# A change to a kernel

A Trainium2 kernel in Tile for eight cores. Each change is traced through the code before it is run; then its result is given, and at the end why.

## The inputs

From the reference program:

~~~python
kernel_name = 'mk_seq_postln_d1_jaxref_r8_15ba76'
_drawn_inputs = setup_float32
def setup_float32(seed: int=0):
    np.random.seed(seed)
    _w = jnp.asarray
    def _L0_attn_setup():
        import jax, jax.numpy as jnp
        import numpy as np
        D_MODEL = 256
        N_HEADS = 16
        SEQ_LEN = 256
        BATCH = 2
        BIAS_MAX = 8.0
        def alibi_bias(n_heads, seq_len, dtype):
            pos = jnp.arange(1 - seq_len, 1, dtype=dtype)
            m = jnp.arange(1, n_heads + 1, dtype=dtype) * (BIAS_MAX / n_heads)
            slopes = 1.0 / 2.0 ** m
            return pos[None, :] * slopes[:, None]
        key = jax.random.key(0)
        k1, k2, k3 = jax.random.split(key, 3)
        s = 1.0 / np.sqrt(D_MODEL)
        x = jax.random.normal(k1, (BATCH, SEQ_LEN, D_MODEL), dtype=jnp.float32)
        Wqkv = jax.random.normal(k2, (3 * D_MODEL, D_MODEL), dtype=jnp.float32) * s
        b_qkv = jnp.zeros((3 * D_MODEL,), dtype=jnp.float32)
        Wout = jax.random.normal(k3, (D_MODEL, D_MODEL), dtype=jnp.float32) * s
        b_out = jnp.zeros((D_MODEL,), dtype=jnp.float32)
        return {'x': x, 'Wqkv': Wqkv, 'b_qkv': b_qkv, 'Wout': Wout, 'b_out': b_out}
    _L0_attn_in = _L0_attn_setup()
    def _L0_ffn_setup():
        import jax, jax.numpy as jnp
        import numpy as np
        TOP_K = 8
        key = jax.random.key(0)
        k0, k1, k2, k3, k4 = jax.random.split(key, 5)
        B, S, H = (1, 128, 256)
        E, I = (64, 96)
        return {'hidden_states': jax.random.normal(k0, (B, S, H), dtype=jnp.float32), 'gate_w': jax.random.normal(k1, (E, H), dtype=jnp.float32) * 0.02, 'w1': jax.random.normal(k2, (E, H, I), dtype=jnp.float32) * 0.02, 'w3': jax.random.normal(k3, (E, H, I), dtype=jnp.float32) * 0.02, 'w2': jax.random.normal(k4, (E, I, H), dtype=jnp.float32) * 0.02}
    _L0_ffn_in = _L0_ffn_setup()
    _d = {'L0_attn_x': _L0_attn_in['x'], 'L0_attn_Wqkv': _L0_attn_in['Wqkv'], 'L0_attn_b_qkv': _L0_attn_in['b_qkv'], 'L0_attn_Wout': _L0_attn_in['Wout'], 'L0_attn_b_out': _L0_attn_in['b_out'], 'L0_ffn_gate_w': _L0_ffn_in['gate_w'], 'L0_ffn_w1': _L0_ffn_in['w1'], 'L0_ffn_w3': _L0_ffn_in['w3'], 'L0_ffn_w2': _L0_ffn_in['w2']}
    _x0 = _d['L0_attn_x']
    _d['L0_attn_x'] = jax.random.normal(jax.random.fold_in(jax.random.key(0), 1), (2, 512, 256), dtype=_x0.dtype)
    del _x0
    return _d
def setup_float32(seed=0):
    import zlib
    import numpy as np
    out = dict(_drawn_inputs(seed))
    spreads = {'L0_attn_b_qkv': (0.0, 0.1), 'L0_attn_b_out': (0.0, 0.1)}
    factors = {'L0_ffn_gate_w': 8.0, 'L0_ffn_w1': 8.0, 'L0_ffn_w3': 8.0, 'L0_ffn_w2': 8.0}
    for name, (base, spread) in spreads.items():
        noise = np.random.default_rng([zlib.crc32(name.encode()), seed]).standard_normal(out[name].shape)
        drawn = base * np.exp(spread * noise) if base else spread * noise
        out[name] = jnp.asarray(drawn.astype(out[name].dtype))
    for name, factor in factors.items():
        out[name] = (out[name] * factor).astype(out[name].dtype)
    return out
def setup_inputs():
    return {k: jnp.asarray(v).astype(jnp.bfloat16) for k, v in setup_float32(0).items()}
~~~

## The kernel

This version passes the check below.

~~~python
from contextlib import ExitStack
import numpy as np
import ml_dtypes
from concourse import mybir
import concourse.bass as bass
from concourse.masks import make_identity
AF = mybir.ActivationFunctionType
ALU = mybir.AluOpType
AX = mybir.AxisListType
BF = mybir.dt.bfloat16
F32 = mybir.dt.float32
I32 = mybir.dt.int32
GROUPS = [list(range(8))]
BHEADS = 8
LIM = 67.0
STEP = 8.0
PIECES = [(0, 3), (1, 2)]
BLK = [[(0, 0, 64, 0), (1, 64, 32, 32), (2, 96, 32, 32), (3, 128, 32, 32)], [(0, 0, 64, 0), (1, 64, 64, 0), (2, 128, 32, 32)]]
DIAG = [[0, 128], [64, 128]]
DEN_MIN = float(np.exp(-64.0))
def input_shard_spec():
    r8 = ("core_a", "core_b", "hbm")
    return {
        "L0_attn_x": ("core_a", None, None),
        "L0_ffn_w1": (r8, None, None),
        "L0_ffn_w3": (r8, None, None),
        "L0_ffn_w2": (r8, None, None),
    }
def _consts():
    bf = ml_dtypes.bfloat16
    slopes = 2.0 ** (-0.5 * (np.arange(16) + 1))
    ident = np.eye(128, dtype=np.float32)
    al = np.zeros((128, 512), np.float32)
    k = np.arange(512)
    for rg in range(4):
        for r, row in enumerate([k % 128, k % 128, k - k % 128, k - k % 128, np.ones(512), np.ones(512)]):
            al[32 * rg + r] = row
    vw = np.ones((128, 4, 16), np.float32)
    for h in range(BHEADS, 16):
        for kt in range(4):
            vw[:, kt, h] = np.exp(slopes[h] * (128 * kt + np.arange(128) - 256))
    p = np.arange(128)
    mp = np.stack([0.25 * ((p // 16) % 2 == 0), 0.25 * ((p // 16) % 2 == 1)], axis=1)
    hind = (p[:, None] // 16 == np.arange(8)[None, :]).astype(np.float32)
    thr = np.tile((4 * (LIM + STEP * np.arange(8))) ** 2, (128, 1))
    stp = np.full((128, 8), -STEP)
    stp[:, 7] = -1e30
    first = np.concatenate([ident, mp, hind, thr, stp, vw.reshape(128, 64)], axis=1).astype(bf)
    perj = np.zeros((4, 128, 384), np.float32)
    slow = np.zeros((4, 128, 1024), np.float32)
    for j in range(4):
        ar = np.zeros((128, 4, 128), np.float32)
        pos = np.concatenate([128 * t + j + 4 * np.arange(32) for t in PIECES[0] + PIECES[1]])
        for h in range(16):
            m, rg, pr = h // 8, (h % 8) // 2, h % 2
            s = slopes[h]
            shi = float(np.float32(s).astype(bf))
            slo = float(np.float32(s - shi).astype(bf))
            off = -s * (pos if h < BHEADS else np.full(128, 256))
            ohi = off.astype(np.float32).astype(bf).astype(np.float64)
            olo = off - ohi
            for r, v in enumerate([shi, slo, shi, slo, ohi, olo]):
                ar[32 * rg + r, 2 * m + pr, :] = v
        mask = (p[:, None] <= j + 4 * np.arange(32)[None, :]).astype(np.float32)
        neg = np.tile(-1e30 * (1 - mask.T), (4, 1))
        perj[j] = np.concatenate([ar[:, 0:2].reshape(128, 256), neg], axis=1)
        for pc in range(2):
            pp = pos[64 * pc + p % 64]
            slow[j, :, 512 * pc:512 * pc + 512] = np.where(k[None, :] > pp[:, None], -1e30, k[None, :] - 256.0)
    shi = np.stack([slopes[2 * i + p // 64] for i in range(8)], axis=1)
    slo = shi - shi.astype(np.float32).astype(bf).astype(np.float64)
    slow = np.concatenate([slow, np.tile(np.concatenate([shi, slo, (1 / vw).reshape(128, 64)], axis=1), (4, 1, 1))], axis=2)
    selx = np.zeros((128, 2, 128), np.float32)
    for i in range(4):
        for e in range(8):
            selx[32 * i + e, e // 4] = p // 32 == e % 4
    perm = ident.reshape(128, 4, 32)[:, PIECES[0] + PIECES[1], :].reshape(128, 128)
    return first, np.concatenate([al, perm], axis=1).astype(bf), perj.astype(bf), slow.astype(bf), selx.reshape(128, 256).astype(bf)
def kernel(tc, ins, outs):
    nc = tc.nc
    x = ins["L0_attn_x"]
    wqkv = ins["L0_attn_Wqkv"]
    bqkv = ins["L0_attn_b_qkv"]
    wout = ins["L0_attn_Wout"]
    bout = ins["L0_attn_b_out"]
    gw = ins["L0_ffn_gate_w"]
    w1, w3, w2 = ins["L0_ffn_w1"], ins["L0_ffn_w3"], ins["L0_ffn_w2"]
    out = outs[0]
    c_first, c_al, c_perj, c_slow, c_selx = _consts()
    d_first = nc.inline_tensor(c_first, name="c_first")
    d_al = nc.inline_tensor(c_al, name="c_al")
    d_perj = nc.inline_tensor(c_perj, name="c_perj")
    d_slow = nc.inline_tensor(c_slow, name="c_slow")
    d_selx = nc.inline_tensor(c_selx, name="c_selx")
    ET = mybir.EngineType
    with tc.manual_schedule(engines={ET.PE, ET.Activation, ET.DVE, ET.Pool}), tc.sbuf_pool(name="sb", bufs=1) as sb, tc.sbuf_pool(name="wk", bufs=3) as wk, \
            ExitStack() as tc_stack, ExitStack() as phase:
        psm = tc_stack.enter_context(tc.psum_pool(name="psm", bufs=4))
        pst = phase.enter_context(tc.psum_pool(name="pst", bufs=2))
        def big(shape, dt, name):
            return pst.tile(shape, dt, name=name, tag="big")
        def small(shape, dt, name):
            return psm.tile(shape, dt, name=name, tag="small")
        cst = sb.tile([128, 218], BF, name="cst")
        ident = cst[:, 0:128]
        hind = cst[:, 130:138]
        thr, stp = cst[:, 138:146], cst[:, 146:154]
        vw = cst[:, 154:218].rearrange("p (t h) -> p t h", t=4)
        al = sb.tile([128, 640], BF, name="al")
        wq = sb.tile([128, 6, 256], BF, name="wq")
        xs = sb.tile([128, 4, 256], BF, name="xs")
        xq = sb.tile([128, 256], BF, name="xq")
        cj = sb.tile([128, 384], BF, name="cj")
        ar = cj[:, 0:256].rearrange("p (a c) -> p a c", a=2)
        neg = cj[:, 256:384]
        brow = sb.tile([4, 128], BF, name="brow")
        bvrow = sb.tile([2, 128], BF, name="bvrow")
        wo = sb.tile([128, 2, 256], BF, name="wo")
        bo = sb.tile([128, 256], BF, name="bo")
        gws = sb.tile([64, 256], BF, name="gws")
        w1s = sb.tile([128, 2, 768], BF, name="w1s")
        w3s = sb.tile([128, 2, 768], BF, name="w3s")
        w1p = sb.tile([128, 2, 768], BF, name="w1p")
        w3p = sb.tile([128, 2, 768], BF, name="w3p")
        w2s = sb.tile([128, 6, 256], BF, name="w2s")
        selx = sb.tile([128, 2, 128], BF, name="selx")
        zw = sb.tile([128, 512], BF, name="zw")
        warm = sb.tile([128, 1], F32, name="warm")
        nc.vector.memset(zw[:], 0.0)
        nc.vector.memset(warm[:], 0.0)
        idg = sb.tile([128, 128], BF, name="idg")
        make_identity(nc, idg[:])
        nc.sync.dma_start(out=xs[:], in_=x[0, :, :].rearrange("(a p) f -> p a f", p=128))
        nc.scalar.dma_start(out=wq[:, 2:4, :], in_=wqkv[256:512, :].rearrange("(a p) f -> p a f", p=128))
        nc.scalar.dma_start(out=cst[:], in_=d_first[:, :])
        pid = nc.sync.partition_id()
        j = nc.sync.snap(pid % 4)
        nc.scalar.dma_start(out=wq[:, 0:2, :], in_=wqkv[0:256, :].rearrange("(a p) f -> p a f", p=128))
        nc.sync.dma_start(out=xq[:], in_=x[0, :, :].rearrange("(p j) f -> p j f", j=4)[:, bass.ds(j, 1), :].rearrange("p j f -> p (j f)"))
        nc.sync.dma_start(out=brow[:], in_=bqkv[0:512].rearrange("(a p) -> a p", p=128))
        nc.sync.dma_start(out=al[:], in_=d_al[:, :])
        nc.sync.dma_start(out=cj[:], in_=d_perj[bass.ds(j, 1), :, :].rearrange("o p f -> p (o f)"))
        nc.sync.dma_start(out=wq[:, 4:6, :], in_=wqkv[512:768, :].rearrange("(a p) f -> p a f", p=128))
        nc.scalar.activation(warm[:], warm[:], AF.Exp)
        nc.sync.dma_start(out=wo[:], in_=wout[:, :].rearrange("(a p) f -> p a f", p=128))
        for pr in range(2):
            nc.sync.dma_start(out=bvrow[pr:pr + 1, :].rearrange("o (h d) -> o h d", h=8),
                              in_=bqkv[512:768].rearrange("(o h r d) -> r o h d", o=1, r=2, d=16)[pr])
        nc.sync.dma_start(out=bo[:], in_=bout[:].rearrange("(o f) -> o f", o=1).broadcast_to([128, 256]))
        nc.sync.dma_start(out=gws[:], in_=gw[:, :])
        for kt in range(2):
            nc.sync.dma_start(out=w1s[:, kt, :].rearrange("p (e i) -> p e i", e=8),
                              in_=w1[:, kt * 128:kt * 128 + 128, :].rearrange("e p i -> p e i"))
            nc.sync.dma_start(out=w3s[:, kt, :].rearrange("p (e i) -> p e i", e=8),
                              in_=w3[:, kt * 128:kt * 128 + 128, :].rearrange("e p i -> p e i"))
        nc.sync.dma_start(out=selx[:], in_=d_selx[:, :].rearrange("p (a f) -> p a f", a=2))
        slow = sb.tile([128, 1104], BF, name="slow")
        for mt in range(6):
            hf, b = mt // 3, mt % 3
            nc.sync.dma_start(out=w2s[:, mt, :], in_=w2[4 * hf:4 * hf + 4, 32 * b:32 * b + 32, :])
        nc.sync.dma_start(out=slow[:], in_=d_slow[bass.ds(j, 1), :, :].rearrange("o p f -> p (o f)"))
        wT = sb.tile([128, 2, 768], BF, name="wT")
        xT = sb.tile([128, 2, 512], BF, name="xT")
        xqT = sb.tile([128, 2, 128], BF, name="xqT")
        woP = sb.tile([128, 2, 256], BF, name="woP")
        woX = sb.tile([128, 2, 2, 128], BF, name="woX")
        gwT = sb.tile([128, 2, 64], BF, name="gwT")
        bias = sb.tile([128, 4], F32, name="bias")
        bv = sb.tile([128, 2], F32, name="bv")
        mpf = sb.tile([128, 2], F32, name="mpf")
        va = sb.tile([128, 4, 16, 17], BF, name="va")
        ones = sb.tile([128, 128], BF, name="ones")
        lnc = sb.tile([128, 2], F32, name="lnc")
        cwx = sb.tile([128, 8, 4, 32], BF, name="cwx")
        nc.gpsimd.memset(ones[:], 1.0)
        nc.gpsimd.memset(lnc[:, 0:1], 1e-5)
        nc.gpsimd.memset(lnc[:, 1:2], -0.5)
        nc.gpsimd.tensor_copy(mpf[:], cst[:, 128:130])
        nc.gpsimd.tensor_copy(va[:, :, :, 16:17], vw.unsqueeze(3))
        nc.gpsimd.memset(cwx[:], 0.0)
        wp = small([128, 512], F32, "wp")
        def spin(k, n=512):
            for i in range(k):
                nc.tensor.matmul(wp[:, 0:n], lhsT=zw[:, 0:128], rhs=zw[:, 0:n], start=True, stop=True)
        spin(5)
        def wsec(sec):
            t = small([128, 2, 256], BF, "wtp")
            for kt in range(2):
                for a in range(2):
                    nc.tensor.transpose(t[:, kt, a * 128:a * 128 + 128], wq[:, 2 * sec + a, kt * 128:kt * 128 + 128], idg[:])
            return t
        nc.gpsimd.tensor_copy(woX[:].rearrange("p a r (h d) -> p a r h d", h=8), wo[:].rearrange("p a (h r d) -> p a r h d", r=2, d=16))
        qf = sb.tile([128, 2, 128], BF, name="qf")
        qm = sb.tile([128, 2, 2, 128], BF, name="qm")
        qs = sb.tile([128, 2, 128], BF, name="qs")
        ks = sb.tile([128, 2, 512], BF, name="ks")
        kT = sb.tile([128, 2, 512], BF, name="kT")
        nq = sb.tile([128, 1], BF, name="nq")
        nq1 = sb.tile([1, 1], BF, name="nq1")
        rq = sb.tile([128, 8], F32, name="rq")
        nk = sb.tile([128, 1], F32, name="nk")
        nk2 = sb.tile([128, 1], F32, name="nk2")
        viol = sb.tile([128, 8], BF, name="viol")
        okx = sb.tile([128, 8], F32, name="okx")
        shf = sb.tile([128, 1], F32, name="shf")
        tx = [small([128, 512], BF, "xtp") for kt in range(2)]
        for kt in range(2):
            for a in range(4):
                nc.tensor.transpose(tx[kt][:, a * 128:a * 128 + 128], xs[:, a, kt * 128:kt * 128 + 128], idg[:])
        nc.scalar.activation(xT[:, 0, :], tx[0][:], AF.Copy)
        nc.vector.tensor_copy(xT[:, 1, :], tx[1][:])
        tk = wsec(1)
        nc.vector.tensor_copy(wT[:, :, 256:512], tk[:])
        tq = wsec(0)
        nc.scalar.activation(wT[:, :, 0:256], tq[:], AF.Copy)
        ts2 = small([128, 512], BF, "tsm")
        for kt in range(2):
            nc.tensor.transpose(ts2[:, kt * 128:kt * 128 + 128], xq[:, kt * 128:kt * 128 + 128], idg[:])
        nc.tensor.transpose(ts2[:, 256:260], brow[:, :], cst[0:4, 0:4])
        ts4 = ts2[:, 0:256].rearrange("p (a t q) -> p a t q", a=2, t=4)
        xq4 = xqT[:].rearrange("p a (t q) -> p a t q", t=4)
        nc.vector.tensor_copy(xq4[:, :, 0:2, :], ts4[:, :, 0::3, :])
        nc.vector.tensor_copy(xq4[:, :, 2:4, :], ts4[:, :, 1:3, :])
        nc.vector.tensor_copy(bias[:], ts2[:, 256:260])
        kp = [big([128, 2, 512], F32, "kp")[:, 0, :] for m in range(2)]
        qp = small([128, 2, 128], F32, "qp")
        def kproj(m):
            for kt in range(2):
                nc.tensor.matmul(kp[m], lhsT=wT[:, kt, 256 + m * 128:256 + m * 128 + 128], rhs=xT[:, kt, :], start=kt == 0, stop=kt == 1)
            nc.scalar.activation(kT[:, m, :], kp[m], AF.Identity, bias=bias[:, 2 + m:3 + m])
        kproj(0)
        for m in range(2):
            for kt in range(2):
                nc.tensor.matmul(qp[:, m, :], lhsT=wT[:, kt, m * 128:m * 128 + 128], rhs=xqT[:, kt, :], start=m + kt == 0, stop=kt == 1,
                                 skip_group_check=True)
        kproj(1)
        nc.vector.tensor_tensor(qf[:], qp[:], bias[:, 0:2].unsqueeze(2).broadcast_to([128, 2, 128]), ALU.add)
        nc.vector.tensor_tensor(qs[:], qf[:], qf[:], ALU.mult)
        for pr in range(2):
            nc.scalar.activation(qm[:, :, pr, :], qf[:], AF.Copy, scale=mpf[:, pr:pr + 1])
        tw = small([128, 2, 256], BF, "wtp")
        for pr in range(2):
            for a in range(2):
                nc.tensor.transpose(tw[:, pr, a * 128:a * 128 + 128], woX[:, a, pr, :], ident)
        np_ = small([128, 512], F32, "nrm")
        for m in range(2):
            nc.tensor.matmul(np_[:, 8 * m:8 * m + 8], lhsT=qs[:, m, :], rhs=hind, start=True, stop=True)
        nc.vector.tensor_tensor(ks[:, 0, :], kT[:, 0, :], kT[:, 0, :], ALU.mult)
        nc.vector.tensor_reduce(nq[:], np_[:, 0:16], AX.X, ALU.max)
        tv = wsec(2)
        nc.scalar.activation(wT[:, :, 512:768], tv[:], AF.Copy)
        nc.scalar.activation(woP[:], tw[:], AF.Copy)
        nc.tensor.matmul(np_[0:1, 16:144], lhsT=nq[:], rhs=ident, start=True, stop=True)
        nc.vector.tensor_tensor(ks[:, 1, :], kT[:, 1, :], kT[:, 1, :], ALU.mult)
        nc.vector.tensor_reduce(nq1[:], np_[0:1, 16:144], AX.X, ALU.max)
        np2 = small([128, 512], F32, "nrm")
        for m in range(2):
            for t in range(4):
                nc.tensor.matmul(np2[:, 32 * m + 8 * t:32 * m + 8 * t + 8], lhsT=ks[:, m, t * 128:t * 128 + 128], rhs=hind, start=True, stop=True)
        nc.tensor.matmul(np_[:, 144:145], lhsT=ones[0:1, :], rhs=nq1[:], start=True, stop=True)
        nc.vector.tensor_reduce(nk2[:], np2[:, 0:64], AX.X, ALU.max)
        nc.vector.tensor_scalar(nk[:], np_[:, 144:145], nk2[:], None, ALU.mult)
        nc.vector.tensor_scalar(viol[:], thr, nk[:], None, ALU.is_lt)
        def vproj(t2):
            vp = small([128, 2, 256], F32, "vp")
            for tt in range(2):
                t = 2 * t2 + tt
                for kt in range(2):
                    nc.tensor.matmul(vp[:, tt, :], lhsT=xT[:, kt, t * 128:t * 128 + 128], rhs=wT[:, kt, 512:768], start=tt + kt == 0, stop=kt == 1,
                                     skip_group_check=True)
            nc.vector.tensor_tensor(va[:, 2 * t2:2 * t2 + 2, :, 0:16], vp[:].rearrange("p t (h d) -> p t h d", h=16),
                                    vw[:, 2 * t2:2 * t2 + 2, :].unsqueeze(3).broadcast_to([128, 2, 16, 16]), ALU.mult)
        pT = [sb.tile([128, 16, 160], BF, name=f"pT{i}") for i in range(2)]
        def scores(pc, st, a, h):
            m, rg, pr = h // 8, (h % 8) // 2, h % 2
            rows, rows6 = slice(32 * rg, 32 * rg + 32), slice(32 * rg, 32 * rg + 6)
            first = h % 2 == 0
            for kt, c0, n, q0 in BLK[pc]:
                q = slice(64 * pc + q0, 64 * pc + q0 + n)
                nc.tensor.matmul(st[:, a, c0:c0 + n], lhsT=kT[rows, m, kt * 128:kt * 128 + 128], rhs=qm[rows, m, pr, q],
                                 start=first, stop=False, skip_group_check=True)
                first = False
                if h < BHEADS:
                    nc.tensor.matmul(st[:, a, c0:c0 + n], lhsT=al[rows6, kt * 128:kt * 128 + 128], rhs=ar[rows6, pr, q],
                                     start=False, stop=False, skip_group_check=True)
            for c0 in DIAG[pc]:
                nc.tensor.matmul(st[:, a, c0:c0 + 32], lhsT=neg[rows, :], rhs=cst[rows, rows], start=False, stop=True, skip_group_check=True)
        def score_mm(i, between=None):
            pc, i4 = i // 4, i % 4
            st = big([128, 2, 512], F32, "st")
            for hh in range(2):
                if hh and between:
                    between()
                for b in range(2):
                    scores(pc, st[:, :, 160 * hh:160 * hh + 160], b, 4 * i4 + 2 * b + hh)
            return st
        def score_exp(i, st):
            pc, i4 = i // 4, i % 4
            nc.scalar.activation(pT[pc][:, 4 * i4:4 * i4 + 4, :].rearrange("p (b h) c -> p b (h c)", b=2), st[:, :, 0:320], AF.Exp, bias=shf[:])
        def score_step(i):
            score_exp(i, score_mm(i))
        def pv_step(cp, pc, i4):
            blks = [(kt, c0 + d, q0 + d) for kt, c0, n, q0 in BLK[pc] for d in range(0, n, 32)]
            for h0 in range(4 * i4, 4 * i4 + 4, 2):
                for kt, c0, q0 in blks:
                    for h in (h0, h0 + 1):
                        p0 = 64 * (h % 2) + q0
                        nc.tensor.matmul(cp[p0:p0 + 32, h // 2, 0:17], lhsT=pT[pc][:, h, c0:c0 + 32], rhs=va[:, kt, h, :],
                                         start=h < 2 and kt == 0, stop=True, skip_group_check=True)
        x1f = [sb.tile([64, 256], F32, name=f"x1f{i}") for i in range(2)]
        def t_ctx(pc, cp):
            ctx = wk.tile([128, 128], BF, name="ctx")
            den = wk.tile([128, 8], F32, name="den")
            rec = wk.tile([128, 8], F32, name="rec")
            nc.vector.tensor_scalar(den[:], cp[:, :, 16], 1e-30, None, ALU.max)
            nc.vector.reciprocal(rec[:], den[:])
            nc.vector.tensor_tensor(ctx[:].rearrange("p (h d) -> p h d", h=8), cp[:, :, 0:16],
                                    rec[:].unsqueeze(2).broadcast_to([128, 8, 16]), ALU.mult)
            return ctx, den
        def t_res(pc):
            yp = small([128, 256], F32, "yp")
            yp = yp[0:64 + 64 * pc, :]
            nc.tensor.matmul(yp, lhsT=al[:, 512:576 + 64 * pc], rhs=xq[:], start=True, stop=False)
            return yp
        def t_bo(pc, yp):
            nc.tensor.matmul(yp, lhsT=al[:, 512:576 + 64 * pc], rhs=bo[:], start=False, stop=False)
        ctxTs = [sb.tile([128, 2, 64], BF, name="ctxT0"), sb.tile([128, 2, 128], BF, name="ctxT1")]
        nc.gpsimd.memset(ctxTs[1][:, :, 0:64], 0.0)
        def t_ctxT(pc, ctx):
            ctxT = ctxTs[pc]
            tc2 = small([128, 128], F32, "tc2")
            nc.tensor.matmul(tc2[:], lhsT=ctx[:], rhs=ident, start=True, stop=True)
            nc.vector.tensor_tensor(ctxT[:, :, 64 * pc:64 * pc + 64], tc2[:].rearrange("p (r q) -> p r q", r=2), bv[:].unsqueeze(2).broadcast_to([128, 2, 64]), ALU.add)
            return ctxT
        def t_out(yp, ctxT):
            for pr in range(2):
                nc.tensor.matmul(yp, lhsT=ctxT[:, pr, :], rhs=woP[:, pr, :], start=False, stop=pr == 1)
        def t_stats(src, rows):
            s6 = wk.tile([128, 6], F32, name="s6")[rows, :]
            mv = wk.tile([128, 2], F32, name="mv")[rows, :]
            rs = wk.tile([128, 2], F32, name="rs")[rows, :]
            nc.vector.bn_stats(s6, src)
            nc.vector.bn_aggr(mv, s6)
            nc.vector.tensor_scalar(rs[:, 1:2], mv[:, 1:2], 1e-5, None, ALU.add)
            nc.gpsimd.tensor_tensor(rs[:, 0:1], rs[:, 1:2], lnc[rows, 1:2], ALU.pow)
            return mv, rs
        def t_norm(dst, src, st):
            nc.vector.tensor_scalar(dst, src, st[0][:, 0:1], st[1][:, 0:1], ALU.subtract, ALU.mult)
        def t_x1T(pc):
            tx1 = small([128, 2, 64], BF, "tx1")
            r = ROWS[pc]
            for m in range(2):
                nc.tensor.transpose(tx1[:, m, :], x1[r, m * 128:m * 128 + 128], cst[r, r])
            if pc:
                nc.scalar.activation(x1T[:, pc, :, :], tx1[:], AF.Copy)
            else:
                nc.vector.tensor_copy(x1T[:, pc, :, :], tx1[:])
        def t_x1f(pc, yp, st):
            r = ROWS[pc]
            nm = wk.tile([128, 1], F32, name="nm")
            nc.vector.scalar_tensor_tensor(nm[r, :], st[0][:, 0:1], -1.0, st[1][:, 0:1], ALU.mult, ALU.mult)
            nc.scalar.activation(x1f[r, :], yp, AF.Identity, bias=nm[r, :], scale=st[1][:, 0:1])
        def t_x1l(pc):
            r = ROWS[pc]
            nc.gpsimd.tensor_tensor(x1l[r, :], x1f[r, :], x1[r, :], ALU.subtract)
        x1l = sb.tile([128, 256], BF, name="x1l")
        x1lT = sb.tile([128, 2, 128], BF, name="x1lT")
        def r_lo():
            tx2 = small([128, 2, 128], BF, "tx1")
            for m in range(2):
                nc.tensor.transpose(tx2[:, m, :], x1l[:, m * 128:m * 128 + 128], ident)
            nc.scalar.activation(x1lT[:], tx2[:], AF.Copy)
        def r_logits():
            lp = small([128, 64], F32, "lp")
            for pc in range(2):
                for m in range(2):
                    nc.tensor.matmul(lp[ROWS[pc], :], lhsT=x1T[:, pc, m, :], rhs=gwT[:, m, :], start=m == 0, stop=False, skip_group_check=True)
            for m in range(2):
                nc.tensor.matmul(lp[:], lhsT=x1lT[:, m, :], rhs=gwT[:, m, :], start=False, stop=m == 1, skip_group_check=True)
            return lp
        m8 = sb.tile([128, 8], F32, name="m8")
        lr = sb.tile([128, 64], F32, name="lr")
        ee = sb.tile([128, 64], F32, name="ee")
        e2 = sb.tile([128, 64], F32, name="e2")
        zz = sb.tile([128, 4], F32, name="zz")
        cwf = sb.tile([128, 64], F32, name="cwf")
        def r_top1(lp):
            nc.vector.max(m8[:], lp[:])
            nc.vector.tensor_scalar(zz[:, 0:1], m8[:, 0:1], -0.5, None, ALU.mult)
            nc.scalar.activation(ee[:], lp[:], AF.Tanh, bias=zz[:, 0:1], scale=0.5)
        def r_rest(lp):
            nc.vector.match_replace(lr[:], m8[:], lp[:], -3.0e38)
        def r_top2():
            nc.vector.tensor_scalar(e2[:], ee[:], -1.0, 1.0, ALU.mult, ALU.add)
            nc.vector.reciprocal(e2[:], e2[:])
        def r_top3():
            nc.vector.scalar_tensor_tensor(ee[:], ee[:], 1.0, e2[:], ALU.add, ALU.mult, accum_out=zz[:, 1:2])
            nc.vector.scalar_tensor_tensor(cwf[:], lr[:], -2.0e38, ee[:], ALU.is_le, ALU.mult, accum_out=zz[:, 2:3])
            nc.vector.scalar_tensor_tensor(zz[:, 3:4], zz[:, 1:2], 1e-20, zz[:, 2:3], ALU.mult, ALU.add)
            nc.vector.reciprocal(zz[:, 3:4], zz[:, 3:4])
            nc.vector.tensor_scalar(cwx[:, :, :, 0:8], cwf[:].rearrange("p (s e) -> p s e", s=8).unsqueeze(2).broadcast_to([128, 8, 4, 8]),
                                    zz[:, 3:4], None, ALU.mult)
        def r_cw():
            for half in range(2):
                tcw = small([128, 4, 128], BF, "tcw")
                for s in range(4):
                    nc.tensor.transpose(tcw[:, s, :], cwx[:, 4 * half + s, :, :].rearrange("p r e -> p (r e)"), ident)
                if half:
                    nc.scalar.activation(cwS[:, 4:8, :], tcw[:], AF.Copy)
                else:
                    nc.vector.tensor_copy(cwS[:, 0:4, :], tcw[:])
        ROWS = [slice(0, 64), slice(64, 128)]
        xT_all = [sb.tile([128, 8, 2, 64], BF, name=f"xTa{i}") for i in range(2)]
        cwR = sb.tile([128, 8, 2, 64], BF, name="cwR")
        cwS = sb.tile([128, 8, 128], BF, name="cwS")
        yR = [[sb.tile([128, 8, 64], BF, name=f"yR{i}{k}") for k in range(2)] for i in range(2)]
        yS = [[sb.tile([128, 8, 64], BF, name=f"yS{i}{k}") for k in range(2)] for i in range(2)]
        oR = [sb.tile([64, 8, 256], BF, name=f"oR{i}") for i in range(2)]
        x1T = sb.tile([128, 2, 2, 64], BF, name="x1T")
        x1 = sb.tile([128, 256], BF, name="x1")
        x1f = sb.tile([128, 256], F32, name="x1f")
        ysm = sb.tile([128, 2, 64], BF, name="ysm")
        shared = [t[:] for l in (xT_all, [cwR], yR[0], yR[1], oR) for t in l]
        vio2 = [sb.tile([128, 8], BF, name=f"vio2{i}") for i in range(2)]
        flag = [sb.tile([128, 1], I32, name=f"flag{i}") for i in range(2)]
        slp = sb.tile([128, 8], F32, name="slp")
        mx = sb.tile([128, 8], F32, name="mx")
        cpx = sb.tile([128, 8, 32], F32, name="cpx")
        def check_den(pc, den):
            nc.vector.tensor_scalar(vio2[pc][:], den[:], DEN_MIN, None, ALU.is_lt)
        def check_sum(pc):
            fp = small([128, 8], F32, "fp")
            nc.tensor.matmul(fp[:], lhsT=ones[:], rhs=vio2[pc][:], start=True, stop=True)
            return fp
        def set_flag(pc, fp):
            nc.vector.tensor_reduce(flag[pc][:], fp[:], AX.X, ALU.max)
        def exact_rows(pc):
            cols = slice(64 * pc, 64 * pc + 64)
            px = small([128, 8, 34], F32, "px")
            winv = slow[:, 1040:1104].rearrange("p (t h) -> p t h", t=4)
            nc.vector.tensor_tensor(slp[:], slow[:, 1024:1032], slow[:, 1032:1040], ALU.add)
            for i in range(8):
                m, rg = i // 4, i % 4
                rows = slice(32 * rg, 32 * rg + 32)
                sp = small([128, 512], F32, "sp")
                ss = wk.tile([128, 512], F32, name="ss")
                pb = wk.tile([128, 512], BF, name="pb")
                pt = wk.tile([128, 4, 2, 64], BF, name="pt")
                for pr in range(2):
                    nc.tensor.matmul(sp[64 * pr:64 * pr + 64, :], lhsT=qm[rows, m, pr, cols], rhs=kT[rows, m, :], start=True, stop=True)
                nc.vector.scalar_tensor_tensor(ss[:], slow[:, 512 * pc:512 * pc + 512], slp[:, i:i + 1], sp[:], ALU.mult, ALU.add)
                nc.vector.tensor_reduce(mx[:, i:i + 1], ss[:], AX.X, ALU.max)
                nc.vector.tensor_scalar(mx[:, i:i + 1], mx[:, i:i + 1], -1.0, None, ALU.mult)
                nc.scalar.activation(pb[:], ss[:], AF.Exp, bias=mx[:, i:i + 1])
                tp = small([128, 4, 128], BF, "tp")
                for kt in range(4):
                    nc.tensor.transpose(tp[:, kt, :], pb[:, 128 * kt:128 * kt + 128], ident)
                nc.vector.tensor_tensor(pt[:], tp[:].rearrange("p t (h q) -> p t h q", h=2),
                                        winv[:, :, 2 * i:2 * i + 2].unsqueeze(3).broadcast_to([128, 4, 2, 64]), ALU.mult)
                for kt in range(4):
                    nc.tensor.matmul(px[:, i, :], lhsT=pt[:, kt, :, :].rearrange("p h q -> p (h q)"),
                                     rhs=va[:, kt, 2 * i:2 * i + 2, :].rearrange("p h d -> p (h d)"), start=i + kt == 0, stop=kt == 3,
                                     skip_group_check=True)
            for pr in range(2):
                nc.vector.tensor_copy(cpx[64 * pr:64 * pr + 64, :, 0:17], px[64 * pr:64 * pr + 64, :, 17 * pr:17 * pr + 17])
            ctx, den = t_ctx(pc, cpx)
            yp = t_res(pc)
            t_bo(pc, yp)
            t_out(yp, t_ctxT(pc, ctx))
            yp = yp[ROWS[pc], :]
            st = t_stats(yp, ROWS[pc])
            t_norm(x1[ROWS[pc], :], yp, st)
            t_x1T(pc)
            t_x1f(pc, yp, st)
            if pc:
                t_x1l(pc)
            nc.scalar.activation(warm[:], warm[:], AF.Silu)
        def load_flag(pc):
            return nc.values_load(flag[pc][0:1, 0:1], min_val=0, max_val=128)
        def recheck(pc, bad):
            with tc.If(bad > 0, preferred_fallthrough_block=False):
                exact_rows(pc)
        for kt in range(2):
            for wp_, ws_ in ((w1p, w1s), (w3p, w3s)):
                for hf in range(2):
                    hs = slice(384 * hf, 384 * hf + 384)
                    nc.gpsimd.tensor_copy(wp_[:, kt, hs].rearrange("p (b e i) -> p b e i", b=3, e=4),
                                          ws_[:, kt, hs].rearrange("p (e b i) -> p b e i", b=3, e=4))
        st_0 = score_mm(0)
        def shift():
            nc.tensor.matmul(np2[:, 64:72], lhsT=ones[:], rhs=viol[:], start=True, stop=True)
            nc.vector.scalar_tensor_tensor(okx[:], np2[:, 64:72], 0.5, stp, ALU.is_gt, ALU.mult, accum_out=shf[:])
            score_exp(0, st_0)
        score_exp(1, score_mm(1, shift))
        vproj(0)
        vproj(1)
        score_step(2)
        score_step(3)
        tw2 = small([128, 3, 64], BF, "wtp")
        for a in range(2):
            nc.tensor.transpose(tw2[:, a, :], gws[:, a * 128:a * 128 + 128], cst[0:64, 0:64])
        nc.tensor.transpose(tw2[:, 2, 0:2], bvrow[:, :], cst[0:2, 0:2])
        nc.vector.tensor_copy(gwT[:], tw2[:, 0:2, :])
        nc.vector.tensor_copy(bv[:], tw2[:, 2, 0:2])
        cp = {0: small([128, 8, 32], F32, "cp")}
        for i in range(3):
            pv_step(cp[0], 0, i)
        yp0 = t_res(0)
        pv_step(cp[0], 0, 3)
        score_step(4)
        t_bo(0, yp0)
        with tc.collective(replica_groups=GROUPS, shared_outs=shared, sems=10) as cc:
            def xcast(pc):
                cc.remote_dma_broadcast_einops(xT_all[pc][:].rearrange("p r a f -> p r (a f)"), x1T[:, pc, :, :].rearrange("p a f -> p (a f)"),
                                               remote_sem=cc.sems[pc], repeat="R p f -> S p R f")
            ctx0, den0 = t_ctx(0, cp[0])
            ctxT0 = t_ctxT(0, ctx0)
            t_out(yp0, ctxT0)
            score_step(5)
            check_den(0, den0)
            fp0 = check_sum(0)
            st0 = t_stats(yp0, ROWS[0])
            set_flag(0, fp0)
            score_step(6)
            bad0 = load_flag(0)
            score_step(7)
            cp[1] = big([128, 2, 512], F32, "cp")[:, 0, 0:256].rearrange("p (h d) -> p h d", h=8)
            t_norm(x1[ROWS[0], :], yp0, st0)
            t_norm(x1f[ROWS[0], :], yp0, st0)
            t_x1T(0)
            for i in range(4):
                pv_step(cp[1], 1, i)
            recheck(0, bad0)
            nc.scalar.activation(warm[:], warm[:], AF.Silu)
            xcast(0)
            t_x1l(0)
            phase.close()
            ctx1, den1 = t_ctx(1, cp[1])
            yp1 = t_res(1)
            t_bo(1, yp1)
            ctxT1 = t_ctxT(1, ctx1)
            check_den(1, den1)
            asb = [sb.tile([128, 6, 512], BF, name=f"asb{i}") for i in range(2)]
            cwB = [sb.tile([128, 2, 512], BF, name=f"cwB{i}") for i in range(2)]
            gs = [sb.tile([128, 6, 512], BF, name=f"gs{i}") for i in range(2)]
            pgu = tc_stack.enter_context(tc.psum_pool(name="pgu", bufs=4))
            gup = {}
            def gu_one(pc, mt, wsb):
                p = pgu.tile([128, 512], F32, name="gu", tag="gu")
                for kt in range(2):
                    nc.tensor.matmul(p[:], lhsT=wsb[:, kt, mt * 128:mt * 128 + 128], rhs=xT_all[pc][:, :, kt, :],
                                     start=kt == 0, stop=kt == 1)
                return p
            def g_mm(pc, mt):
                nc.scalar.activation(gs[pc][:, mt, :], gu_one(pc, mt, w1p)[:], AF.Silu)
            def u_mm(pc, mt):
                gup[pc, mt] = gu_one(pc, mt, w3p)
            def gu_mm(pc, mt):
                g_mm(pc, mt)
                u_mm(pc, mt)
            cc.wait_inc(cc.sems[0], 16, acquire=[xT_all[0][:]])
            g_mm(0, 0)
            t_out(yp1, ctxT1)
            yp1 = yp1[ROWS[1], :]
            st1 = t_stats(yp1, ROWS[1])
            def gu_mul(pc, mt):
                nc.vector.tensor_tensor(gs[pc][:, mt, :], gs[pc][:, mt, :], gup[pc, mt][:], ALU.mult)
            def gu_mul2(pc, mt):
                ub = wk.tile([128, 512], BF, name="ub")
                nc.scalar.activation(ub[:], gup[pc, mt][:], AF.Copy)
                nc.gpsimd.tensor_tensor(gs[pc][:, mt, :], gs[pc][:, mt, :], ub[:], ALU.mult)
            def gu(pc, mt):
                gu_mm(pc, mt)
                gu_mul(pc, mt)
            def cwprep(pc):
                ps = [small([128, 512], F32, "cwp") for hf in range(2)]
                for hf in range(2):
                    rows = slice(32 * (2 * pc + hf), 32 * (2 * pc + hf) + 32)
                    nc.tensor.matmul(ps[hf][:], lhsT=selx[rows, hf, :], rhs=cwR[rows, :, pc, :], start=True, stop=True)
                return ps
            def acw(eng, pc, mts):
                for mt in mts:
                    eng.tensor_tensor(asb[pc][:, mt, :], gs[pc][:, mt, :], cwB[pc][:, mt // 3, :], ALU.mult)
            def yout(pc, ht):
                for n0, n in ((0, 256), (256, 128), (384, 128)) if pc and ht else ((0, 512),):
                    p = small([128, 512], F32, "yps")
                    order = (3, 4, 5, 0, 1, 2) if pc else (2, 3, 0, 4, 5, 1)
                    for k, mt in enumerate(order):
                        nc.tensor.matmul(p[:, 0:n], lhsT=w2s[:, mt, ht * 128:ht * 128 + 128], rhs=asb[pc][:, mt, n0:n0 + n],
                                         start=k == 0, stop=k == 5)
                    nc.scalar.activation(yS[pc][ht][:, n0 // 64:(n0 + n) // 64, :], p[:, 0:n].rearrange("p (r f) -> p r f", f=64), AF.Copy)
                cc.remote_dma_broadcast_einops(yR[pc][ht][:], yS[pc][ht][:], remote_sem=cc.sems[3 + 2 * pc + ht], rearrange="R p S f -> S p R f")
            def ysum(pc, ht):
                cc.wait_inc(cc.sems[3 + 2 * pc + ht], 16, acquire=[yR[pc][ht][:]])
                if pc == 0:
                    with nc.allow_low_precision("sum of eight bf16 addends kept in bf16"):
                        nc.vector.tensor_reduce(ysm[:, ht, :], yR[pc][ht][:].rearrange("p r f -> p f r"), AX.X, ALU.add)
            def zstart(pc):
                zp = small([64, 2, 128], F32, "zp")
                nc.tensor.matmul(zp[:].rearrange("p h d -> p (h d)"), lhsT=cst[ROWS[pc], ROWS[pc]], rhs=x1[ROWS[pc], :], start=True, stop=True)
                return zp
            def zadd(zp, pc, ht):
                zh = zp[:, ht, :]
                if pc:
                    for r in range(8):
                        nc.tensor.matmul(zh, lhsT=yR[pc][ht][:, r, :], rhs=ident, start=False, stop=True, skip_group_check=True)
                else:
                    nc.tensor.matmul(zh, lhsT=ysm[:, ht, :], rhs=ident, start=False, stop=True, skip_group_check=True)
            def z_stats(s6):
                mv = wk.tile([128, 2], F32, name="mv")[0:64, :]
                rs = wk.tile([128, 2], F32, name="rs")[0:64, :]
                nc.vector.bn_aggr(mv, s6)
                nc.scalar.activation(rs[:, 0:1], mv[:, 1:2], AF.Abs_reciprocal_sqrt, bias=lnc[0:64, 0:1])
                return mv, rs
            def zout(pc, zp, st):
                ob = wk.tile([64, 256], BF, name="ob")
                if pc:
                    t_norm(ob[:].rearrange("p (h d) -> p h d", h=2), zp[:], st)
                    for i in range(2):
                        q = slice(32 * i, 32 * i + 32)
                        cc.remote_dma_broadcast_einops(oR[pc][q, :, :], ob[q, :], remote_sem=cc.sems[8 + i], repeat="R p f -> S p R f")
                else:
                    nm = wk.tile([128, 1], F32, name="nm")
                    nc.vector.scalar_tensor_tensor(nm[0:64, :], st[0][:, 0:1], -1.0, st[1][:, 0:1], ALU.mult, ALU.mult)
                    nc.scalar.activation(ob[:].rearrange("p (h d) -> p h d", h=2), zp[:], AF.Identity, bias=nm[0:64, :], scale=st[1][:, 0:1])
                    cc.remote_dma_broadcast_einops(oR[pc][:], ob[:], remote_sem=cc.sems[7], repeat="R p f -> S p R f")
            def store(pc):
                if pc == 0:
                    cc.wait_inc(cc.sems[7], 16, acquire=[oR[pc][:]])
                for i in range(2):
                    if pc:
                        cc.wait_inc(cc.sems[8 + i], 16, acquire=[oR[pc][32 * i:32 * i + 32, :, :]])
                    t = PIECES[pc][i]
                    eng = nc.sync
                    eng.dma_start(out=out[:, 128 * t:128 * t + 128, :].rearrange("b (q j) d -> q b (j d)", j=4),
                                  in_=oR[pc][32 * i:32 * i + 32, :, :].rearrange("q (b j) d -> q b (j d)", b=2))
            u_mm(0, 0)
            fp1 = check_sum(1)
            set_flag(1, fp1)
            g_mm(0, 1)
            t_norm(x1[ROWS[1], :], yp1, st1)
            t_norm(x1f[ROWS[1], :], yp1, st1)
            u_mm(0, 1)
            g2 = gu_one(0, 2, w1p)
            t_x1T(1)
            t_x1l(1)
            gu_mul(0, 0)
            recheck(1, load_flag(1))
            xcast(1)
            gu_mul(0, 1)
            u_mm(0, 2)
            r_lo()
            nc.scalar.activation(gs[0][:, 2, :], g2[:], AF.Silu)
            gu_mul(0, 2)
            g_mm(0, 3)
            lp = r_logits()
            r_top1(lp)
            u_mm(0, 3)
            gu_mul(0, 3)
            r_rest(lp)
            gu_mm(0, 4)
            r_top2()
            gu_mul2(0, 4)
            r_top3()
            gu_mm(0, 5)
            gu_mul2(0, 5)
            cc.wait_inc(cc.sems[1], 16, acquire=[xT_all[1][:]])
            gu_mm(1, 0)
            g_mm(1, 1)
            r_cw()
            cc.remote_dma_broadcast_einops(cwR[:].rearrange("p r a f -> p r (a f)"), cwS[:], remote_sem=cc.sems[2], rearrange="R p S f -> S p R f")
            gu_mul(1, 0)
            u_mm(1, 1)
            gu_mul(1, 1)
            gu(1, 2)
            g_mm(1, 3)
            cc.wait_inc(cc.sems[2], 16, acquire=[cwR[:]])
            ps0 = cwprep(0)
            ps1 = cwprep(1)
            u_mm(1, 3)
            nc.scalar.activation(cwB[0][:, 0, :], ps0[0][:], AF.Copy)
            nc.vector.tensor_copy(cwB[0][:, 1, :], ps0[1][:])
            nc.scalar.activation(cwB[1][:, 0, :], ps1[0][:], AF.Copy)
            acw(nc.gpsimd, 0, (0, 1))
            gu_mul(1, 3)
            acw(nc.vector, 0, (2, 3))
            gu(1, 4)
            nc.scalar.activation(cwB[1][:, 1, :], ps1[1][:], AF.Copy)
            acw(nc.vector, 0, (4, 5))
            gu(1, 5)
            acw(nc.gpsimd, 1, (0, 1, 2))
            acw(nc.vector, 1, (3, 4, 5))
            yout(0, 0)
            yout(0, 1)
            nc.scalar.activation(warm[:], lnc[:, 0:1], AF.Abs_reciprocal_sqrt)
            yout(1, 0)
            yout(1, 1)
            ysum(0, 0)
            ysum(0, 1)
            zp0 = zstart(0)
            zadd(zp0, 0, 0)
            zadd(zp0, 0, 1)
            s60 = wk.tile([64, 6], F32, name="s60")
            nc.vector.bn_stats(s60[:], zp0[:].rearrange("p h d -> p (h d)"))
            sz0 = z_stats(s60[:])
            zp1 = zstart(1)
            s61 = wk.tile([64, 6], F32, name="s61")
            for ht in range(2):
                ysum(1, ht)
                zadd(zp1, 1, ht)
                if ht == 0:
                    zout(0, zp0, sz0)
            nc.vector.bn_stats(s61[:], zp1[:].rearrange("p h d -> p (h d)"))
            sz1 = z_stats(s61[:])
            store(0)
            zout(1, zp1, sz1)
            store(1)
~~~

## The check

Each version is built for the chip and then run in the instruction-level simulator with its race detector on. The run must end, and the outputs must be finite and agree with the reference within bounds. A version can fail by a data race, a semaphore race, a deadlock, NaN or inf, wrong values, a read of memory that it has not written, or a refusal by the build. The simulator fills memory that was never written with NaN and refuses most reads of bytes that still belong to an earlier tile. Tile gives a tile its slot at its first write; tiles of one tag take their slots in the order in which the code first writes them, while other ready work may be reordered; a deadlock over slots is found when the kernel is built.

## Change 1, to the kernel above

~~~diff
--- before.py
+++ after.py
@@ -515,14 +515,15 @@
                                                remote_sem=cc.sems[pc], repeat="R p f -> S p R f")
             ctx0, den0 = t_ctx(0, cp[0])
             ctxT0 = t_ctxT(0, ctx0)
-            t_out(yp0, ctxT0)
-            score_step(5)
+            score_exp(5, score_mm(5, lambda: t_out(yp0, ctxT0)))
             check_den(0, den0)
             fp0 = check_sum(0)
             st0 = t_stats(yp0, ROWS[0])
             set_flag(0, fp0)
             score_step(6)
             bad0 = load_flag(0)
+            yp1 = t_res(1)
+            t_bo(1, yp1)
             score_step(7)
             cp[1] = big([128, 2, 512], F32, "cp")[:, 0, 0:256].rearrange("p (h d) -> p h d", h=8)
             t_norm(x1[ROWS[0], :], yp0, st0)
@@ -536,8 +537,6 @@
             t_x1l(0)
             phase.close()
             ctx1, den1 = t_ctx(1, cp[1])
-            yp1 = t_res(1)
-            t_bo(1, yp1)
             ctxT1 = t_ctxT(1, ctx1)
             check_den(1, den1)
             asb = [sb.tile([128, 6, 512], BF, name=f"asb{i}") for i in range(2)]
~~~

### Trace

1. The hunks, in order.
 - Hunk 1a: `t_out(yp0, ctxT0)` moves from before `score_step(5)` into its middle, as the `between` callable of `score_mm(5, ...)`. It touches `yp0` (tag small), `ctxTs[0]`, `woP` and the big tile `st` of step 5.
 - Hunk 1b: `yp1 = t_res(1)` and `t_bo(1, yp1)` are placed after `load_flag(0)` and before `score_step(7)`. They write a small tile of 128 partitions by 256 fp32 from `al`, `xq` and `bo`.
 - Hunk 2: the old copies of those two lines, after `phase.close()`, are removed.

2. Does the lambda run once, and before its results are read? In `score_mm`, `for hh in range(2): if hh and between: between()` calls it only at hh=1. PE order becomes heads 4 and 6 of piece 1 (i=5 gives pc=1, i4=1), then two `t_out` matmuls, then heads 5 and 7. `score_exp(5, ...)` follows with the returned `st`, so step 5 still has its one exp. `yp0` is next read by `t_stats(yp0, ROWS[0])`, written later in the code. Closed.

3. Can the interleaved matmuls damage an open group? Heads 4 and 6 start their banks of `st` with `first = h % 2 == 0`; heads 5 and 7 use `start=False` on columns 160 to 319. `t_out` uses `start=False` and targets `yp0`, a small tile in its own bank. The Trainium skill's PSUM page says that `first_mm` clears bits only within the bank written; `t_out` clears none, and the `st` starts lie in other banks. The `yp0` group therefore still accumulates on `t_res(0)` and `t_bo(0)`.

4. Could `t_out` wait on something behind it on PE? It needs `ctxT0`, which comes from `tc2`; that matmul is in `t_ctxT(0, ctx0)`, earlier on PE. The DVE add needs `tc2` and `bv`, and the DVE work before it reads `cp[0]`, complete after `pv_step(cp[0], 0, 3)`. Nothing there reads `st` of step 5. That `st` needs the big slot of step 3, whose exp is already ahead on ACT. No cycle.

5. Are the operands of the early `t_res(1)` and `t_bo(1)` ready? `al[:, 512:640]` is the permutation loaded by `d_al`; `xq` and `bo` have DMAs near the top. `t_res(0)` and `t_bo(0)` already use the same three tensors. `yp[0:128, :]` has 128 output partitions and lhsT has 128 columns, so the shapes agree. `t_out(yp1, ctxT1)` still comes later, after `ctxT1` exists.

6. Does `yp1` find a slot among the four? Small tiles around it are `cp[0]`, `yp0`, `tc2` and `fp0`. `cp[0]` is last read in `t_ctx`, `tc2` in the add; both precede. `fp0` ends at `set_flag(0, fp0)`. So `yp0` and `yp1` are the only long holders, and `tx1` of `t_x1T(0)` fits.

7. The longer life crosses `recheck(0, bad0)`. Does `exact_rows(0)` still fit with one slot held? `px` is held through i=0..7, with one `sp` and one `tp` per trip.
 - i=0: `yp1`, `px`, `sp`, `tp` make four at most; `px` is first written after `tp` exists, and `sp` is already read by then.
 - i=4 and i=7: `sp` ends at the `ss` operation, before `tp` is filled from `pb`; `tp` ends at the `pt` multiply, before the `px` matmuls. The next `sp` waits on no later instruction.
 - After the loop, `px` ends at the `cpx` copies, then inner `yp`, `tc2` and `tx1` come, with `yp1` at most four.
 Would slots handed out in strict rotation block at `yp1`? `px` itself outlives fourteen further `sp`/`tp` tiles in the unchanged loop, which strict rotation over four could not serve; release frees a slot for any next tile. `yp0` was last read by `t_norm(x1f[ROWS[0], :], yp0, st0)`, ahead of the If. Closed.

8. Is the partial sum in `yp1` preserved across the branch and `pv_step(cp[1], ...)`? Its bank stays its own until the last reads, `t_norm(x1f[ROWS[1], :], yp1, st1)`. `cp[1]` and `st` lie in `pst`; the inner tiles are in other psm banks. The bits that `t_res(1)` set remain, so `t_out(yp1, ctxT1)` adds. The rebound `yp1` and the local `yp` of `exact_rows` do not collide in name.

9. Does `phase.close()` affect it? It closes `pst`; `yp1` comes from `psm`, opened on `tc_stack`. The banks of `pgu` wait for `cp[1]` as before. No collective semaphore is moved, and `recheck(1, ...)` begins after the last use of `yp1`.

10. Weighing: no fault was found. The riskiest access is `yp1` held open through `exact_rows(0)`; the peak of four small tiles closes it, since each `sp` and `tp` ends before its successor needs a slot. The forecast is a pass, with small doubt about slot handling around the If.

Verdict before the run: it passes the check (chance of passing: 90 in 100).

### Result

The version deadlocked.

~~~text
concourse.bass_interp.DeadlockException: Deadlock detected!
Tile sp_816 (needed by I-813, BassTileConditionalBlock from kernel.py::481) is waiting for a slot of tag 'small' of pool 'psm' (bufs=4); only 1 of that tag's slots is held (by yp_701), but this control-flow block can't start until as many are free as its body uses.
If the tiles on a line above must be live at the same time, raise bufs= for their tag or give some of them another tag.
Core 0, ins I-1008, InstActivation from kernel.py::535 deadlocked waiting for instruction I-1007, InstActivation from kernel.py::477 to complete in instruction I-1008
Core 0, ins I-1008, InstActivation from kernel.py::535 deadlocked waiting for instruction I-813, BassTileConditionalBlock from kernel.py::481 to start in instruction I-1008
Core 0, ins I-1009, InstRemoteDMABroadcastHostgenTriggerAnt from kernel.py::514 deadlocked waiting for instruction I-1003, InstTensorCopy from kernel.py::357 to complete in instruction I-1009
Core 0, ins I-1009, InstRemoteDMABroadcastHostgenTriggerAnt from kernel.py::514 deadlocked waiting for instruction I-813, BassTileConditionalBlock from kernel.py::481 to start in instruction I-1009
Core 0, ins I-1010, InstTensorTensor from kernel.py::365 deadlocked waiting for instruction I-1006, InstActivation from kernel.py::362 to complete in instruction I-1010
Core 0, ins I-1010, InstTensorTensor from kernel.py::365 deadlocked waiting for instruction I-999, InstTensorScalarPtr from kernel.py::348 to complete in instruction I-1010
Core 0, ins I-1010, InstTensorTensor from kernel.py::365 deadlocked waiting for instruction I-1009, InstRemoteDMABroadcastHostgenTriggerAnt from kernel.py::514 to start in instruction I-1010
Core 0, ins I-1011, BassTilePoolBoundary (release boundary of pool pst) from kernel.py::538 deadlocked waiting for instruction I-1015, InstTensorScalarPtr from kernel.py::315 to complete in instruction I-1011
[cut]
~~~

## Trying a fix

The first line says that the conditional block I-813 needs tile sp_816 and cannot start until as many small slots are free as its body uses. Only yp_701 holds one of four. That tile is likely the early yp1, since yp0 is last read before the If. Three free slots do not suffice, so the body of exact_rows(0) must claim all four, whatever its peak of live tiles. yp1 is released only after t_out(yp1, ctxT1) and the t_norm reads, which follow recheck(0, bad0). The early `yp1 = t_res(1)` closes this circle. The message is cut. A repair must open yp1 after the block. A fifth bank is missing: psm fills four and pst the other four. Hence only the two early lines move, to just behind recheck(0, bad0).

~~~diff
--- before.py
+++ after.py
@@ -523,6 +523,4 @@
             score_step(6)
             bad0 = load_flag(0)
-            yp1 = t_res(1)
-            t_bo(1, yp1)
             score_step(7)
             cp[1] = big([128, 2, 512], F32, "cp")[:, 0, 0:256].rearrange("p (h d) -> p h d", h=8)
@@ -533,4 +531,6 @@
                 pv_step(cp[1], 1, i)
             recheck(0, bad0)
+            yp1 = t_res(1)
+            t_bo(1, yp1)
             nc.scalar.activation(warm[:], warm[:], AF.Silu)
             xcast(0)
~~~

At recheck(0, bad0) no small tile is live across the branch, so all four slots can be free. yp1 then opens before phase.close() and still ahead of t_ctx(1, cp[1]); it uses psm, so it does not hold pst. The interleaved t_out(yp0, ctxT0) stays, with its inputs produced earlier and its bank separate from st. The remaining risk is a fault of that interleaving which the slot deadlock hid; no such cycle appears. Chance of passing: 94 in 100.

The patched version passed the check.

The run confirms that nothing else in the change blocks the check; the patched version was not run on a chip. The patch cures the slot fault and keeps the interleaved `t_out`. It gives up the early `yp1`, since no PE instruction separates its new place from its old one. "A repair must open yp1 after the block" is too strong: fewer slots used by the body of `exact_rows` would also serve.

## Why change 1 failed

The rule that decides is that a Tile `If` is scheduled as one unit and, for a tag none of whose slots its own tiles hold yet, starts only when as many slots are free as its whole body uses. The first half is documented for Tile; the message adds the slots. In the passing kernel no `small` tile was live across either recheck: `yp0` and `yp1` were each last read, by their own `t_norm`, before the recheck that follows.

On a chip. The build stops while the instructions are being ordered, so no program exists and nothing reaches a chip.

The trace in hindsight. Step 7 went wrong. It reached the right place, `yp1` held through `exact_rows(0)`, and closed it with "at most four". It assumed that the If can start as long as its slots can be taken and released one by one, as in straight code. The count to make was the slots that the whole body uses, here all four, plus any tile held from outside across the block: five against `bufs=4`.

The count is also loose as a live count: step 7 says `sp` is read before `tp` is filled and `px` comes after, so `px`, `sp` and `tp` never need to be live together in one trip. By plain liveness the body needs two, and `yp1` makes three. That sum fits with room to spare and so hides the rule that decides. Step 8's remark that the inner tiles lie in other `psm` banks is true of any tile beside a live one, but it does not show that the block can start. Step 10 repeats the error of step 7. The patched version leaves the body as it is and takes the held tile out of the sum.

To carry over. When a change makes a tile that the body does not use live across a Tile If, and the body's own tiles hold none of that tag's slots yet, count the slots of its tag that the whole body uses, and require that many free beside the held tile before the block starts; live counts inside the body do not decide whether it starts.
